# A change to a kernel

A Trainium2 kernel in raw Bass. Each change is traced through the code before it is run; then its result is given, and at the end why.

## The inputs

The reference program's inputs, by name, type and shape:

~~~text
x: float32 [16, 128, 160, 160]
L0_conv_proj_w: float32 [64, 128]
L0_conv_dw1_w3: float32 [64, 1, 3, 3]
L0_conv_dw1_b3: float32 [64]
L0_conv_dw1_w5: float32 [64, 1, 5, 5]
L0_conv_dw1_b5: float32 [64]
L0_conv_dw2_w7: float32 [64, 1, 7, 7]
L0_conv_dw2_b7: float32 [64]
L0_conv_dw2_w9: float32 [64, 1, 9, 9]
L0_conv_dw2_b9: float32 [64]
L0_conv_dw2_w11: float32 [64, 1, 11, 11]
L0_conv_dw2_b11: float32 [64]
L0_conv_att1_w: float32 [2, 64]
L0_conv_att1_b: float32 [2]
L0_conv_att2_w: float32 [3, 64]
L0_conv_att2_b: float32 [3]
L0_conv_sp_w: float32 [2, 2, 7, 7]
L0_conv_sp_b: float32 [2]
~~~

## The kernel

This version passes the check below. Parts that the changes do not touch are left out, as marked.

~~~python
from contextlib import ExitStack
import concourse.bass as bass
from concourse import mybir
ALU = mybir.AluOpType
ACT = mybir.ActivationFunctionType
AX = mybir.AxisListType
F32 = mybir.dt.float32
I32 = mybir.dt.int32
H = W = 160
PIX = H * W
C, C2 = 128, 64
K1 = (3, 5)
K2 = (7, 9, 11)
Q1 = 4
RIN1, ROUT1 = 32, 28
NB1 = 6
T1 = W // Q1
TO1 = T1 + 1
N1 = NB1 * TO1
J1 = 11
WB1 = 8 * RIN1
G = 4
NG = C2 // G
WH = W // 2
FW = 16
NF = WH // FW
NFS = NB1 * NF
XCR = 3
MAPS_AFTER = 8
RR, CC = 6, 10
PB = RR * CC
BR, BK = 9, 6
NPHS = (5, 4)
SL = 270
SLO = 243
TY, TJ = 23, 20
WS2 = 360
SHIFTS = ((0, 0), (-1, 0), (1, 0), (0, 1), (-1, 1), (1, 1))
NT = 27
NU2 = 5
ROWS2 = 18
NU1 = 16
PX1 = 80
SPB = 40
W1B = 5
MEAN_STEPS, ROUTE_STEPS = 17, 30
EARLY = 6
STEPS2 = 9 * NU2
AFTER = {pair: [] for pair in range(C2 // 2)}
for _u, _pair in zip(range(EARLY, NU1), (0, 3, 6, 9, 12, 15, 18, 21, 24, 27)):
    AFTER[_pair].append(("f1", _u))
AFTER[3].insert(0, ("gt", 0))
for _c in range((STEPS2 + 1) // 2):
    AFTER[4 + _c - (_c + 1) // 5].append(("f2", _c))
AFTER_LAST = {pair: [] for pair in range(C2 // 2)}
AFTER_LAST[0] = [("gt", 0), ("f1", 0)]
for _c in range((STEPS2 + 1) // 2):
    AFTER_LAST[1 + _c].append(("f2", _c))
for _u in range(1, NU1):
    AFTER_LAST[2 * _u].append(("f1", _u))
def conv_block(nc, x, proj_w, w1, b1, w2, b2, att1_w, att1_b, att2_w, att2_b, sp_w, sp_b, out):
    B = x.shape[0]
    ctx = ExitStack()
    with ctx:
        def sb(name, shape, dt=F32):
            return ctx.enter_context(nc.sbuf_tensor(name, shape, dt))
        def sem(name):
            return ctx.enter_context(nc.semaphore(name))
        def dram(name, shape, dt=F32):
            return nc.dram_tensor(name, shape, dt).ap()
        pad1_d = dram("pad1_d", (2 * C2 * J1, 64))
        padsp_d = dram("padsp_d", (28, 128))
        band1_d = dram("band1_d", (RIN1, 2, C2, J1 * 32))
        bandsp_d = dram("bandsp_d", (48, 28, 64))
        tab2_d = dram("tab2_d", (3, C2, TJ, TY * CC))
        w2_d = dram("w2_d", (3, 64, C2, WS2))
        bias_d = dram("bias_d", (2, C2))
        nat_d = dram("nat_d", (B, H, W, C2))
        strip_d = dram("strip_d", (3, BK, 54, 30 * C2))
        map1_d = dram("map1_d", (B, 2, 168, W))
        map2_d = dram("map2_d", (B, 2, 168, W))
        gate_d = dram("gate_d", (B, 168, W))
        X = sb("X", [128, NB1, TO1, C2])
        L = sb("L", [128, SL * C2])
# ... lines 85 to 91 stand in the diff
        binf = [RA[:, 2880 + 1080 * q:2880 + 1080 * q + 1080] for q in range(2)]
        xc = [RA[:, 512 * q:512 * q + 512] for q in range(XCR)]
        Mt = RA[0:NT, 1536:3696].rearrange("p (m z) -> p m z", m=2)
        nat1 = RA[:, 1536:2496]
        m1 = RA[:, 3696:4336].rearrange("p (b w) -> p b w", b=4)
        XE = Xf[:, 2624:10144]
        at = [[t[0:PX1, 1280 * q:1280 * q + 1280].rearrange("p (r j c) -> p r j c", r=2, j=10) for q in range(2)] for t in (RA, XE)]
        pr = [[t[0:PX1, 2560 + 1280 * q:2560 + 1280 * q + 1280] for q in range(2)] for t in (RA, XE)]
        xf = [RE[:, 0:ROWS2 * W], RO[:, 0:ROWS2 * W]]
        MM = sb("MM", [128, 1464])
        w1t = [t.rearrange("p (c z) -> p c z", c=2) for t in [RE[:, 2880 + 704 * j:2880 + 704 * j + 704] for j in range(3)]
               + [MM[:, 704 * j:704 * j + 704] for j in range(2)]]
        xa = [[t[:, 800 * q:800 * q + 800] for q in range(3)] for t in (RX[:, 13120:15520], XE[:, 5120:7520])]
        sg = RO[64:64 + SPB, 0:1280].rearrange("p (o n) -> p o n", o=2)
        Gt = RO[0:NT, 0:1080]
        Gp = RO[0:NT, 1080:2232].rearrange("p (f z) -> p f z", f=9)
        Lc = L[:, :].rearrange("p (n c) -> p n c", c=C2)
        ident = sb("ident", [128, 128])
        wsp = sb("wsp", [128, 7, 128])
        minc = sb("minc", [128, 4, W + 6])
        M1 = MM[:, 0:492].rearrange("p (m z) -> p m z", m=2)
        M2 = MM[:, 492:978].rearrange("p (m z) -> p m z", m=2)
        M2a = MM[:, 978:1464].rearrange("p (m z) -> p m z", m=2)
        mask = sb("mask", [32, 18])
        G1 = sb("G1", [PX1, NU1, 2, 10])
        G2s = sb("G2s", [128, SL])
        wn1 = sb("wn1", [C2, 34])
        projt = sb("projt", [C, C2])
        a1t = sb("a1t", [C2, 2])
        a2t = sb("a2t", [C2, 3])
        b1n = sb("b1n", [C2, 2])
        b2n = sb("b2n", [C2, 3])
        attb = sb("attb", [1, 5])
        spbt = sb("spbt", [128, 2])
        bias1 = sb("bias1", [128, C2])
        part = sb("part", [128, NB1, 6])
        stats = sb("stats", [128, 5, 5])
        psx = sb("psx", [C2, 5, 5])
        srow = sb("srow", [C2, 5, 5])
        swin = sb("swin", [C2, 5, 5])
        wmul = sb("wmul", [C2, 25 + 9])
        pooled = sb("pooled", [C2, 3])
        lg = sb("lg", [1, 32])
        idx = sb("idx", [1, 4], I32)
        tab2 = L[0:C2, 0:3 * TJ * TY * CC].rearrange("p (v j y u) -> p v j y u", v=3, j=TJ, y=TY)
        pad2 = L[0:C2, 13800:13800 + 3 * TY * 29].rearrange("p (v y z) -> p v y z", v=3, y=TY)
        pad1 = L[0:C2, 15801:15801 + 2 * J1 * 64].rearrange("p (v j z) -> p v j z", v=2, j=J1)
        padsp = RA[0:1, 0:28 * 128].rearrange("p (r z) -> p r z", z=128)
        btile = RA[0:C2, 3584:3584 + 3 * WS2].rearrange("p (v z) -> p v z", v=3)
        spw = RA[0:1, 4664:4664 + 196]
        wnat = RS[0:C2, 0:285]
        psA = [ctx.enter_context(nc.psum_tensor(f"psA{i}", [128, 512], F32)) for i in range(2)]
        psB = [ctx.enter_context(nc.psum_tensor(f"psB{i}", [128, 512], F32)) for i in range(2)]
        psC = [ctx.enter_context(nc.psum_tensor(f"psC{i}", [128, 512], F32)) for i in range(4)]
        waits_met = sem("waits_met")
        s_wnat = sem("s_wnat")
        s_memset = sem("s_memset")
        s_zeroed = sem("s_zeroed")
        s_pad = sem("s_pad")
        pad1_stored = sem("pad1_stored")
        pads_stored = sem("pads_stored")
        tab2_stored = sem("tab2_stored")
        s_band1 = sem("s_band1")
        s_band = sem("s_band")
        s_tables = sem("s_tables")
        s_wsp = sem("s_wsp")
        s_ones = sem("s_ones")
        pad2_done = sem("pad2_done")
        psum_set = sem("psum_set")
        ident_zero = sem("ident_zero")
        ident_ready = sem("ident_ready")
        x_loaded = [sem(f"x_loaded{i}") for i in range(3)]
        x_zeroed = sem("x_zeroed")
        x_summed = sem("x_summed")
        proj_mm = sem("proj_mm")
        xc_ready = sem("xc_ready")
        turn_mm = sem("turn_mm")
        proj_evac = sem("proj_evac")
        stats_ready = sem("stats_ready")
        stats_mm = sem("stats_mm")
# ... lines 172 to 176 left out
        idx_taken = sem("idx_taken")
        bias_loaded = sem("bias_loaded")
        w1_loaded = [sem(f"w1_loaded{i}") for i in range(W1B)]
        w1_steps = sem("w1_steps")
        w1_ready = sem("w1_ready")
        conv1_mm = sem("conv1_mm")
        conv1_evac = sem("conv1_evac")
        red1_steps = sem("red1_steps")
        nat1_ready = sem("nat1_ready")
        map1_stored = sem("map1_stored")
        att1_stored = sem("att1_stored")
        strip_stored = sem("strip_stored")
        landed = sem("landed")
        w2_loaded = [sem(f"w2_loaded{i}") for i in range(4)]
        w2_doubled = sem("w2_doubled")
        bin_ready = sem("bin_ready")
        conv2_mm = sem("conv2_mm")
        conv2_evac = sem("conv2_evac")
        red2_parts = sem("red2_parts")
        red2_joined = sem("red2_joined")
        red2_steps = sem("red2_steps")
        map2_mm = sem("map2_mm")
        map2_evac = sem("map2_evac")
        map2_stored = sem("map2_stored")
        min_loaded = sem("min_loaded")
        min_steps = sem("min_steps")
        sp_mm = sem("sp_mm")
        sig_done = sem("sig_done")
        gate_sum = sem("gate_sum")
        gate_stored = sem("gate_stored")
        g1_loaded = sem("g1_loaded")
        g2_loaded = sem("g2_loaded")
        g2_spread = sem("g2_spread")
        g2_mm = sem("g2_mm")
        g2_ready = sem("g2_ready")
        att2_gated = sem("att2_gated")
        f2_mm = sem("f2_mm")
        f2_add = sem("f2_add")
        xf_loaded = [sem(f"xf_loaded{i}") for i in range(2)]
        out2_stored = [sem(f"out2_stored{i}") for i in range(2)]
        at_loaded = [sem(f"at_loaded{i}") for i in range(2)]
        xa_loaded = [sem(f"xa_loaded{i}") for i in range(3)]
        pr_ready = sem("pr_ready")
        early_at = [sem(f"early_at{i}") for i in range(2)]
        early_xa = [sem(f"early_xa{i}") for i in range(3)]
        early_stored = [sem(f"early_stored{i}") for i in range(3)]
        f1_mm = sem("f1_mm")
        f1_add = sem("f1_add")
        out1_stored = [sem(f"out1_stored{i}") for i in range(3)]
        X2 = (32 + 32 + 16, 32 + 32)
        NZ = 12
        ST1, SST, LND, MP2 = 16 * 24, 16 * 18, 16 * 24, 16 * 12
        def wait(eng, s, value):
            if isinstance(value, int) and value <= 0:
                return
            eng.wait_ge(s, value)
        def wait_alone(eng, s, value):
            if isinstance(value, int) and value <= 0:
                return
            eng.wait_ge(s, value)
            eng.sem_inc(waits_met)
        def repeat(eng, lo, hi, body, written=0):
            for i in range(lo, min(lo + written, hi)):
                body(i)
            if lo + written < hi:
                with eng.Fori(lo + written, hi) as i:
                    body(i)
        class Turn:
            def __init__(self, s):
                fixed = isinstance(s, int)
                self.s, self.m, self.n, self.k = s, s - 2, s - 3, s - 1
                self.new = not fixed or s < B
                self.two = not fixed or 2 <= s <= B + 1
                self.one = not fixed or 3 <= s <= B + 1
                if fixed and s == B + 1:
                    self.n = B - 1
                self.also = fixed and s == B
                self.after = AFTER_LAST if fixed and s == B + 1 else AFTER
                self.conv2 = not fixed or 1 <= s <= B
                self.next = not fixed or s + 1 < B
# ... lines 257 to 267 stand in the diff
        def view(ap, offset, dims):
            return bass.AP(ap.tensor, ap.offset + offset, [list(ap.ap[0])] + [list(d) for d in dims])
        def wait_x(eng, s, b):
            eng.wait_ge(x_loaded[XBUF[b]], 16 * (XPER[XBUF[b]] * s + XNTH[b]))
        def w1_count(s, pair):
            return 16 * ((7 if pair % W1B < 2 else 6) * s + pair // W1B + 1)
        def begin_of(n):
            return 0 if isinstance(n, int) and n >= B - 2 else EARLY
        def place(n, u):
            return 1 if u < EARLY or (isinstance(n, int) and n >= B - 3) else 0
        def among(lo, hi, ring, q):
            return sum(1 for u in range(lo, hi) if u % ring == q)
        def before(n, ring, q):
            full = 1 if isinstance(n, int) and n == B - 1 else 0
            return among(EARLY, NU1, ring, q) * (n - full) + full * among(0, NU1, ring, q)
        def is_early(n, u):
            return u < begin_of(n)
        def at_wait(eng, n, u):
            q = u % 2
            if is_early(n, u):
                eng.wait_ge(early_at[q], 16 * (among(0, EARLY, 2, q) * n + u // 2 + 1))
            else:
                eng.wait_ge(at_loaded[q], 16 * (before(n, 2, q) + among(begin_of(n), u + 1, 2, q)))
        def xa_wait(eng, n, u):
            q = u % 3
            if is_early(n, u):
                eng.wait_ge(early_xa[q], 32 * (among(0, EARLY, 3, q) * n + u // 3 + 1))
            else:
                eng.wait_ge(xa_loaded[q], 32 * (before(n, 3, q) + among(begin_of(n), u + 1, 3, q)))
        def xf_count(m, u):
            return X2[u % 2] * m + (32 * (u // 2 + 1) if u < 4 else 80)
        def row_groups(r):
            return ((0, 48), (48, 6 if r == 0 else 5))
        block = ctx.enter_context(nc.Block())
        @block.sync
        def _(sp):
            sp.dma_start(xbuf[2][:, :, :], x[0, :, 2 * ROUT1 - 2:2 * ROUT1 + 30, :]).then_inc(x_loaded[2], 16)
            with nc.allow_non_contiguous_dma(reason="small weights, once"):
                o = 0
                for n, w in enumerate((*w1, *w2)):
                    kk = w.shape[2] * w.shape[3]
                    src = w.rearrange("c a h w -> c (a h w)")
                    sp.dma_start(wnat[:, o:o + kk], src).then_inc(s_wnat, 16)
                    if n < 2:
                        sp.dma_start(wn1[:, o:o + kk], src).then_inc(s_wnat, 16)
                    o += kk
                sp.dma_start(spw[:, :], bass.AP(sp_w.tensor, sp_w.offset, [[196, 1], [1, 196]])).then_inc(s_wnat, 16)
                sp.dma_start(projt[:, :], proj_w.rearrange("o c -> c o")).then_inc(s_wnat, 16)
                sp.dma_start(a1t[:, :], att1_w.rearrange("o c -> c o")).then_inc(s_wnat, 16)
                sp.dma_start(a2t[:, :], att2_w.rearrange("o c -> c o")).then_inc(s_wnat, 16)
                for v in range(2):
                    sp.dma_start(b1n[:, v:v + 1], bass.AP(b1[v].tensor, 0, [[1, C2], [1, 1]])).then_inc(s_wnat, 16)
                for v in range(3):
                    sp.dma_start(b2n[:, v:v + 1], bass.AP(b2[v].tensor, 0, [[1, C2], [1, 1]])).then_inc(s_wnat, 16)
                sp.dma_start(attb[:, 0:2], bass.AP(att1_b.tensor, 0, [[2, 1], [1, 2]])).then_inc(s_wnat, 16)
                sp.dma_start(attb[:, 2:5], bass.AP(att2_b.tensor, 0, [[3, 1], [1, 3]])).then_inc(s_wnat, 16)
                sp.dma_start(spbt[:, :], bass.AP(sp_b.tensor, 0, [[0, 128], [1, 2]])).then_inc(s_wnat, 16)
                for v in range(2):
                    sp.dma_start(bias_d[v:v + 1, :], bass.AP(b1[v].tensor, 0, [[C2, 1], [1, C2]])).then_inc(s_wnat, 16)
            def expand(band, pad, rows, n, width, done):
                sp.dma_start(bass.AP(band.tensor, 0, [[width, n], [n * width, rows], [1, width]]),
                             bass.AP(pad.tensor, width - 1, [[2 * width, n], [-1, rows], [1, width]])).then_inc(done, 16)
            sp.wait_ge(pad1_stored, 16)
            expand(band1_d, pad1_d, RIN1, 2 * C2 * J1, 32, s_band1)
            sp.wait_ge(pads_stored, 16 * 5)
            expand(bandsp_d, padsp_d, 48, 28, 64, s_band)
            sp.wait_ge(s_band, 16)
            sp.wait_ge(s_memset, 2)
            for i in range(2):
                sp.dma_start(wsp[64 * i:64 * i + 48, :, :].rearrange("p k (o z) -> p (k o) z", o=2),
                             bandsp_d[:, 14 * i:14 * i + 14, :]).then_inc(s_wsp, 16)
            sp.wait_ge(tab2_stored, 16)
            for v in range(3):
                for rr in range(RR):
                    for dc in range(2):
                        src = bass.AP(tab2_d.tensor, (v * C2 * TJ + CC * dc) * TY * CC + (5 - rr) * CC,
                                      [[TY * CC, CC], [TJ * TY * CC, C2], [1, 180]])
                        sp.dma_start(w2_d[v, CC * rr:CC * rr + CC, :, 180 * dc:180 * dc + 180], src).then_inc(s_tables, 16)
            def store_map2(m):
                for mm in range(2):
# ... lines 348 to 370 left out
            def load_xf(m, u):
                for par in range(2 if u < 4 else 1):
                    n = min(ROWS2, H - 36 * u - 18 * par)
                    sp.dma_start(xf[u % 2][64 * par:64 * par + 64, 0:n * W],
                                 x[m, C2:C, 36 * u + 18 * par:36 * u + 18 * par + n, :].rearrange("c h w -> c (h w)")
                                 ).then_inc(xf_loaded[u % 2], 16)
            def store_xf(m, u):
                sp.wait_ge(f2_add, 45 * m + 9 * (u + 1))
                for par in range(2 if u < 4 else 1):
                    n = min(ROWS2, H - 36 * u - 18 * par)
                    sp.dma_start(out[m, C2:C, 36 * u + 18 * par:36 * u + 18 * par + n, :].rearrange("c h w -> c (h w)"),
                                 xf[u % 2][64 * par:64 * par + 64, 0:n * W]).then_inc(out2_stored[u % 2], 16)
            def load_gate(m):
                wait_alone(sp, gate_sum, m + 1)
                sp.dma_start(gate_d[m, 0:H, :].rearrange("(b i) w -> i b w", i=SPB),
                             sg[:, 0, :].rearrange("p (b w) -> p b w", w=W)).then_inc(gate_stored, 16)
                wait_alone(sp, gate_stored, 16 * (m + 1))
                for cg in range(2):
                    for k in range(3):
                        n = 10 if (cg, k) == (1, 2) else 30
                        src = bass.AP(gate_d.tensor, m * (168 * W) + 90 * cg + 30 * k, [[18 * W, BR], [W, 18], [1, n]])
                        dst = Gt[k:NT:3, 540 * cg:540 * cg + 540].rearrange("p (r j) -> p r j", j=30)[:, :, 0:n]
                        sp.dma_start(dst, src).then_inc(g2_loaded, 16)
            def land(s, bc):
                for p, po, r, lo, hi in ((0, 0, 0, 0, 192), (1, 0, 0, 192, 320), (1, 128, 1, 0, 64), (2, 0, 1, 64, 256)):
                    src = bass.AP(strip_d.tensor, (p * BK + bc) * 54 * 1920 + po, [[192, PB], [6 * 1920, BR], [1, hi - lo]])
                    sp.dma_start(Lc[64 * r:64 * r + PB].rearrange("p (n f) c -> p n (f c)", f=5)[:, BR * bc:BR * bc + BR, lo:hi],
                                 src).then_inc(landed, 16)
            def store_att1(s):
                wait_alone(sp, conv1_evac, 32 * (s + 1))
                for b in range(NB1):
                    n = min(ROUT1, H - ROUT1 * b)
                    for k in range(Q1):
                        t0, j = (1 if k < 2 else 0), (k + 2) % 4
                        dst = bass.AP(nat_d.tensor, s * (PIX * C2) + (ROUT1 * b * W + j) * C2, [[W * C2, n], [Q1 * C2, T1], [1, C2]])
                        sp.dma_start(dst, X[32 * k:32 * k + n, b, t0:t0 + T1, :]).then_inc(att1_stored, 16)
            def load_x2(s):
                sp.dma_start(xsb[2][:, :, :], x[s, :, 2 * ROUT1 - 2:2 * ROUT1 + 30, :]).then_inc(x_loaded[2], 16)
            def early_load_at(m, u):
                sp.dma_start(at[1][u % 2].rearrange("p r j c -> p r (j c)"),
                             bass.AP(nat_d.tensor, m * (PIX * C2) + u * (10 * W * C2), [[10 * C2, PX1], [5 * W * C2, 2], [1, 640]])
                             ).then_inc(early_at[u % 2], 16)
            def early_load_xa(m, u):
                for k in range(2):
                    src = bass.AP(x.tensor, m * (C * PIX) + u * (10 * W) + 5 * W * k, [[PIX, C2], [1, 800]])
                    sp.dma_start(xa[1][u % 3][64 * k:64 * k + 64, :], src).then_inc(early_xa[u % 3], 16)
            def early_store(m, u):
                wait_alone(sp, f1_add, 32 * m + 2 * u + 2)
                for k in range(2):
                    dst = bass.AP(out.tensor, m * (C * PIX) + u * (10 * W) + 5 * W * k, [[PIX, C2], [1, 800]])
                    sp.dma_start(dst, xa[1][u % 3][64 * k:64 * k + 64, :]).then_inc(early_stored[u % 3], 16)
            def begin_early(m):
                for u in range(2):
                    early_load_at(m, u)
                for u in range(3):
                    early_load_xa(m, u)
            def early_pieces(m):
                for u in range(EARLY):
                    if u + 2 < EARLY:
                        wait_alone(sp, pr_ready, 16 * m + u + 1)
                        early_load_at(m, u + 2)
                    early_store(m, u)
                    if u >= 1 and u + 2 < EARLY:
                        q = (u + 2) % 3
                        wait_alone(sp, early_stored[q], 32 * (among(0, EARLY, 3, q) * m + (u - 1) // 3 + 1))
                        early_load_xa(m, u + 2)
            def make_strips(s):
                wait_alone(sp, landed, LND * s)
                if isinstance(s, int) and s == 0:
                    sp.wait_ge(s_zeroed, 16 * NZ)
                for p in range(3):
                    for p0, n in row_groups(p):
                        d0 = p * BK * 54 * 1920 + p0 * 1920
                        f0 = s * (PIX * C2) + (p + 3 * p0) * W * C2
                        for do, fo, strips, run in ((54 * 1920, 15 * C2, 4, 1920), (15 * C2, 0, 1, 960), (5 * 54 * 1920, 135 * C2, 1, 1600)):
                            mid = [[54 * 1920, strips]] if strips > 1 else []
                            mid2 = [[1920, strips]] if strips > 1 else []
                            sp.dma_start(bass.AP(strip_d.tensor, d0 + do, [[1920, n]] + mid + [[1, run]]),
                                         bass.AP(nat_d.tensor, f0 + fo, [[3 * W * C2, n]] + mid2 + [[1, run]])).then_inc(strip_stored, 16)
            def load_g1(m):
                wait_alone(sp, pr_ready, 16 * m)
                sp.dma_start(G1[:, :, :, :].rearrange("p u r j -> p (u r) j"),
                             bass.AP(gate_d.tensor, m * (168 * W), [[10, PX1], [800, 32], [1, 10]])).then_inc(g1_loaded, 16)
            def turn(t):
                s, m = t.s, t.m
# ... lines 456 to 463 stand in the diff
                        load_g1(m)
                    if t.conv2:
                        wait_alone(sp, strip_stored, SST * s)
                    for u in range(NU2):
                        store_xf(m, u)
                        if t.conv2:
                            land(s - 1, u)
                        if u < 3:
                            wait_alone(sp, out2_stored[u % 2], xf_count(m, u))
                            load_xf(m, u + 2)
                    if t.conv2:
                        land(s - 1, 5)
                elif t.conv2:
                    sp.wait_ge(s_ones, 1)
                    wait_alone(sp, strip_stored, SST * s)
                    for bc in range(BK):
                        land(s - 1, bc)
                if t.new:
                    store_att1(s)
                if t.two and (t.new or t.conv2):
                    load_g1(m)
                if t.new:
                    wait_alone(sp, att1_stored, ST1 * (s + 1))
                    wait_alone(sp, red1_steps, s + 1)
                    if t.early:
                        begin_early(m)
                    if t.next:
                        load_x2(s + 1)
                    if t.early:
                        early_pieces(m)
                    make_strips(s)
            samples(sp, turn)
            for q in range(2):
                sp.wait_ge(out2_stored[q], X2[q] * B)
            sp.wait_ge(s_tables, 16 * 36)
            sp.wait_ge(g1_loaded, 16 * B)
            for q in range(3):
                sp.wait_ge(early_stored[q], 32 * among(0, EARLY, 3, q) * (B - 2))
        @block.gpsimd
        def _(pool):
# ... lines 504 to 510 stand in the diff
            nc.gpsimd.memset(G2s[:, :], 1.0).then_inc(s_memset, 1)
            pool.wait_ge(ident_zero, 1)
            nc.gpsimd.affine_select(ident[:, :], ident[:, :], [[-1, 128]], ALU.not_equal, 1.0, base=0,
                                    channel_multiplier=1).then_inc(ident_ready, 1)
            pool.wait_ge(s_memset, 2)
            nc.gpsimd.affine_select(mask[:, 16:18], mask[:, 16:18], [[0, 2]], ALU.is_ge, 0.0, base=23,
                                    channel_multiplier=-1).then_inc(s_memset, 1)
            pool.wait_ge(s_memset, 3)
            pool.wait_ge(ident_ready, 1)
# ... lines 520 to 531 stand in the diff
                    wait_alone(pool, proj_mm, NF * (NB1 * s + done))
            def load_x(s, b):
                free_x(s, b)
                lo, hi = max(0, ROUT1 * b - 2), min(H, ROUT1 * b + 30)
                i0 = lo - (ROUT1 * b - 2)
                pool.dma_start(xsb[b][:, i0:i0 + hi - lo, :], x[s, :, lo:hi, :]).then_inc(x_loaded[XBUF[b]], 16)
            def zero_rows(s, b):
                free_x(s, b)
                rows = slice(0, 2) if b == 0 else slice(H - (ROUT1 * b - 2), RIN1)
                nc.gpsimd.memset(xsb[b][:, rows, :], 0.0).then_inc(x_zeroed, 1)
                wait_alone(pool, x_zeroed, 2 * s + (1 if b == 0 else 2))
            load_x(0, 0)
            load_x(0, 1)
            def zero(dst, parts, times, n):
                pool.dma_start(dst, view(minc[0:parts, :, :], 0, [[0, times], [1, n]])).then_inc(s_zeroed, 16)
            sd = strip_d.tensor
            for half in range(2):
                zero(bass.AP(sd, 480 * half, [[1920, 54], [BK * 54 * 1920, 3], [1, 480]]), 54, 3, 480)
            zero(bass.AP(sd, 5 * 54 * 1920 + 1600, [[1920, 54], [BK * 54 * 1920, 3], [1, 320]]), 54, 3, 320)
            for p in range(1, 3):
                zero(bass.AP(sd, ((p * BK + 1) * 54 + 53) * 1920, [[54 * 1920, 4], [480, 4], [1, 480]]), 4, 4, 480)
            zero(bass.AP(sd, (BK * 54 + 53) * 1920 + 960, [[BK * 54 * 1920, 2], [480, 2], [1, 480]]), 2, 2, 480)
            zero(bass.AP(sd, ((BK + 5) * 54 + 53) * 1920, [[BK * 54 * 1920, 2], [400, 4], [1, 400]]), 2, 4, 400)
            for md in (map1_d, map2_d):
                zero(bass.AP(md.tensor, 0, [[168 * W, 2 * B], [240, 2], [1, 240]]), 2 * B, 2, 240)
                zero(bass.AP(md.tensor, 163 * W, [[168 * W, 2 * B], [400, 2], [1, 400]]), 2 * B, 2, 400)
            zero(bass.AP(gate_d.tensor, 160 * W, [[168 * W, B], [640, 2], [1, 640]]), B, 2, 640)
            def set_ones():
                pool.wait_ge(tab2_stored, 16)
                nc.gpsimd.memset(L[:, :], 1.0).then_inc(s_ones, 1)
                pool.wait_ge(s_ones, 1)
            def double_w2(k, h, j):
                wait_alone(pool, w2_loaded[j], 16 * (k * 8 + h + 1))
                nc.gpsimd.tensor_copy(w2t[j][64:128, :, :], w2t[j][0:64, :, :]).then_inc(w2_doubled, 1)
            def store_map1(s):
                wait_alone(pool, nat1_ready, s + 1)
                for m in range(2):
                    v = nat1[64 + 32 * m:64 + 32 * m + 28, :].rearrange("p (b w) -> p b w", w=W)
                    d = map1_d[s, m, 3:3 + 140, :].rearrange("(b i) w -> i b w", i=ROUT1)
                    pool.dma_start(d, v[:, 0:5, :]).then_inc(map1_stored, 16)
                    pool.dma_start(map1_d[s, m, 143:163, :], v[0:20, 5, :]).then_inc(map1_stored, 16)
            def load_at(n, u):
                pool.dma_start(at[place(n, u)][u % 2].rearrange("p r j c -> p r (j c)"),
                               bass.AP(nat_d.tensor, n * (PIX * C2) + u * (10 * W * C2), [[10 * C2, PX1], [5 * W * C2, 2], [1, 640]])
                               ).then_inc(at_loaded[u % 2], 16)
            def load_xa(n, u):
                for k in range(2):
                    src = bass.AP(x.tensor, n * (C * PIX) + u * (10 * W) + 5 * W * k, [[PIX, C2], [1, 800]])
                    pool.dma_start(xa[place(n, u)][u % 3][64 * k:64 * k + 64, :], src).then_inc(xa_loaded[u % 3], 16)
            def store_xa(n, u):
                wait_alone(pool, f1_add, 32 * n + 2 * u + 2)
                for k in range(2):
                    dst = bass.AP(out.tensor, n * (C * PIX) + u * (10 * W) + 5 * W * k, [[PIX, C2], [1, 800]])
                    pool.dma_start(dst, xa[place(n, u)][u % 3][64 * k:64 * k + 64, :]).then_inc(out1_stored[u % 3], 16)
            def begin1(t, n):
                s, m, u0 = t.s, t.m, begin_of(n)
                wait_alone(pool, f1_mm, 32 * n + 2 * u0)
                if place(n, u0):
                    pool.wait_ge(att1_stored, ST1 * B)
                    pool.wait_ge(red1_steps, B)
                    for q in range(3):
                        pool.wait_ge(early_stored[q], 32 * among(0, EARLY, 3, q) * (B - 2))
                else:
                    wait_alone(pool, map1_stored, 64 * s)
                    wait_alone(pool, turn_mm, NFS * (s + 1))
                    wait_alone(pool, x_summed, NB1 * (s + 1))
                    wait_alone(pool, min_steps, 3 * (m + 1))
                for u in range(u0, u0 + 2):
                    load_at(n, u)
                for u in range(u0, u0 + 2):
                    wait_alone(pool, out1_stored[u % 3], 32 * before(n, 3, u % 3))
                    load_xa(n, u)
            def piece1(n, u):
                if u < NU1 - 2:
                    wait_alone(pool, pr_ready, 16 * n + u + 1)
                    load_at(n, u + 2)
                    q = (u + 2) % 3
                    wait_alone(pool, out1_stored[q], 32 * (before(n, 3, q) + among(begin_of(n), u + 2, 3, q)))
                    load_xa(n, u + 2)
                store_xa(n, u)
            def turn(t):
                s, n, k = t.s, t.n, t.k
                if t.new:
                    for b in range(3, NB1):
                        if b == NB1 - 1:
                            zero_rows(s, b)
                        load_x(s, b)
                if isinstance(s, int) and s == 0:
                    set_ones()
                if t.one:
                    begin1(t, n)
                    for u in range(begin_of(n), NU1):
# ... lines 624 to 636 stand in the diff
                        piece1(n + 1, g)
                        if g < NG - 2:
                            for p in range(2):
                                double_w2(k, (g + 2) // 2, 2 * (g % 2) + p)
                elif t.conv2:
                    def pairs(h):
                        for j in range(4):
                            double_w2(k, h, j)
                    repeat(pool, 1, 8, pairs)
                if t.conv2:
                    wait_alone(pool, w2_doubled, 32 * (k + 1))
                if t.new:
                    store_map1(s)
            samples(pool, turn)
            for q in range(3):
                pool.wait_ge(out1_stored[q], 32 * (before(B - 1, 3, q) + among(0, NU1, 3, q)))
            pool.wait_ge(map1_stored, 64 * B)
            pool.wait_ge(s_zeroed, 16 * NZ)
        @block.scalar
        def _(act):
            act.wait_ge(s_pad, 1)
            act.dma_start(pad1_d.rearrange("(v c j) z -> c v (j z)", v=2, c=C2),
                          pad1.rearrange("p v j z -> p v (j z)")).then_inc(pad1_stored, 16)
            act.wait_ge(s_pad, 3)
            act.dma_start(padsp_d.rearrange("(a r) z -> a r z", a=1), padsp).then_inc(pads_stored, 16)
            for r in range(PB, 64):
                act.dma_start(w2_d[:, r, :, :].rearrange("v c z -> c v z"), btile).then_inc(pads_stored, 16)
            act.wait_ge(s_pad, 4)
            act.dma_start(tab2_d.rearrange("v c j z -> c v (j z)"), tab2.rearrange("p v j y u -> p v (j y u)")).then_inc(tab2_stored, 16)
            def drain(s, f, n):
                act.wait_ge(proj_mm, n + 1)
                wait(act, turn_mm, n - XCR + 1)
                nc.scalar.activation(xc[f % XCR], psA[f % 2][:, :], ACT.Identity).then_inc(xc_ready, 1)
            def evac_proj(s, f, n):
                b, k = divmod(f, NF)
                act.wait_ge(turn_mm, n + 1)
                dst = X[:, b, 0:T1, :].rearrange("p (v t) c -> p t v c", v=2)[:, 4 * k:4 * k + 4, :, :]
                nc.scalar.activation(dst, psB[f % 2][:, :].rearrange("p (t v c) -> p t v c", t=4, v=2),
                                     ACT.Identity).then_inc(proj_evac, 1)
            def project(s):
                n0 = NFS * s
                if isinstance(s, int) and s == 0:
                    act.wait_ge(pads_stored, 16 * 5)
                drain(s, 0, n0)
                wait_alone(act, red1_steps, s)
                wait_alone(act, att1_stored, ST1 * s)
                for f in range(1, NFS):
                    if f == NF + 1:
                        for q in range(3):
                            wait_alone(act, early_stored[q], 32 * among(0, EARLY, 3, q) * (s - 2))
                    if f == 4 * NF + 1:
                        wait_alone(act, x_summed, NB1 * s + 3)
                    drain(s, f, n0 + f)
                    evac_proj(s, f - 1, n0 + f - 1)
                evac_proj(s, NFS - 1, n0 + NFS - 1)
            def load_w1(pair, v1):
                act.dma_start(w1t[pair % W1B][0:32, :, :].rearrange("p c z -> p (c z)"),
                              band1_d[:, v1, 2 * pair:2 * pair + 2, :].rearrange("p c z -> p (c z)")).then_inc(w1_loaded[pair % W1B], 16)
            def widen_w1(s, pair):
                t = w1t[pair % W1B]
                wait_alone(act, w1_loaded[pair % W1B], w1_count(s, pair))
                nc.scalar.activation(t[32:64, :, 32:352], t[0:32, :, 0:320], ACT.Identity).then_inc(w1_steps, 1)
            def double_w1(s, pair):
                t = w1t[pair % W1B]
                wait_alone(act, w1_steps, 32 * s + pair + 1)
                nc.scalar.activation(t[64:128, :, 96:352], t[0:64, :, 32:288], ACT.Identity).then_inc(w1_ready, 1)
            def evac_conv1(s, pair):
                for ch in range(2):
                    c = 2 * pair + ch
                    ins = nc.scalar.activation(X[:, :, :, c:c + 1].rearrange("p b t c -> p (b t c)"),
                                               psA[pair % 2][:, ch * N1:(ch + 1) * N1], ACT.Identity, bias=bias1[:, c:c + 1])
                ins.then_inc(conv1_evac, 1)
            def sigmoids(m):
                wait_alone(act, out2_stored[1], X2[1] * m)
                wait_alone(act, x_summed, NB1 * min(m + 3, B) if isinstance(m, int) else NB1 * (m + 3))
                for hf in range(2):
                    act.wait_ge(sp_mm, 2 * m + hf + 1)
                    for o in range(2):
                        ins = nc.scalar.activation(sg[:, o, 320 * hf:320 * hf + 320], psB[hf][64 * o:64 * o + SPB, 0:320],
                                                   ACT.Sigmoid, bias=spbt[64 * o:64 * o + SPB, o:o + 1])
# ... lines 717 to 732 left out
            def turn(t):
                s, m, n, k = t.s, t.m, t.n, t.k
                if t.new:
# ... lines 736 to 738 left out
                if t.new:
# ... lines 740 to 753 left out
                for g in range(NG):
                    if t.new:
                        for pair in (2 * g, 2 * g + 1):
                            wait_alone(act, conv1_mm, s * 32 + pair + 1)
# ... lines 758 to 764 left out
                    if g == NG - 2 and t.conv2:
# ... lines 766 to 772 left out
                        last = 2 if t.new else 1
# ... lines 774 to 794 left out
        def _(pe):
            pe.wait_ge(s_wnat, 16 * 21)
            def project(s, b, k):
                n = (s * NB1 + b) * NF + k
                if k == 0:
                    wait_x(pe, s, b)
                    if b == 0 or b == NB1 - 1:
                        pe.wait_ge(x_zeroed, 2 * s + (1 if b == 0 else 2))
# ... lines 803 to 807 left out
                ins.then_inc(proj_mm, 1)
            def turn_x(s, b, k):
                f = b * NF + k
# ... lines 811 to 826 left out
            def project_all(t):
# ... lines 828 to 831 left out
                fills = [(b, k) for b in range(NB1) for k in range(NF)]
# ... lines 833 to 856 left out
            def conv1(s, pair):
# ... lines 858 to 867 left out
                ins.then_inc(conv1_mm, 1)
# ... lines 869 to 905 left out
            def conv2(k, g, q, h):
                wait_alone(pe, bin_ready, 16 * k + g + 1)
                src = binf[q].rearrange("p (c f k b) -> p c f k b", c=G, f=5, k=BK)
                for p in range(2):
                    wait_alone(pe, w2_doubled, 32 * k + 4 * h + 2 * q + p + 1)
# ... lines 911 to 926 left out
            def turn(t):
                s, m, n, k = t.s, t.m, t.n, t.k
                if t.new:
# ... lines 930 to 942 left out
                for pair in range(C2 // 2):
                    if t.new:
# ... lines 945 to 963 left out
                if t.conv2:
# ... lines 965 to 975 left out
                    elif t.early:
# ... lines 977 to 989 left out
        def _(dve):
# ... lines 991 to 1024 left out
            def take_x(s, b):
                wait_x(dve, s, b)
                own = slice(2, 2 + (ROUT1 if b < NB1 - 1 else H - ROUT1 * (NB1 - 1)))
                xs = xsb[b]
                if b == 0 or b == NB1 - 1:
                    dve.wait_ge(x_zeroed, 2 * s + (1 if b == 0 else 2))
# ... lines 1031 to 1036 left out
                nc.vector.tensor_reduce(part[:, b, 0:1], xs[:, own, :], AX.XY, ALU.add).then_inc(x_summed, 1)
            def stats_total(s):
                dve.wait_ge(x_summed, NB1 * (s + 1))
# ... lines 1040 to 1100 left out
            def spread1(s):
                dve.wait_ge(red1_steps, s + 1)
                wait_alone(dve, map1_stored, 64 * s)
                for m in range(2):
                    a = M1[:, m, :].rearrange("p (b t) -> p b t", t=TO1)
                    d = nat1[64 + 32 * m:64 + 32 * m + ROUT1, :].rearrange("p (b t k) -> p b t k", b=NB1, k=Q1)
# ... lines 1107 to 1215 left out
            def turn(t):
# ... lines 1217 to 1219 left out
                if t.new:
                    for b in range(2, NB1 - 1):
# ... lines 1222 to 1224 left out
                if t.new:
                    take_x(s, NB1 - 1)
# ... lines 1227 to 1231 left out
                if t.one and (t.new or t.conv2):
# ... lines 1233 to 1235 left out
                for pair in range(C2 // 2):
                    for what, u in t.after[pair]:
# ... lines 1238 to 1241 left out
                        if what != "f1" and t.two:
                            if what == "gt":
# ... lines 1244 to 1246 left out
                                if not t.new and not t.conv2:
# ... lines 1248 to 1253 left out
                if t.new:
                    reduce1(s)
                if t.next:
# ... lines 1257 to 1269 left out
                elif t.early:
# ... lines 1271 to 1285 left out
                elif t.conv2:
# ... lines 1287 to 1289 left out
                if t.new:
# ... lines 1291 to 1318 left out
~~~

## The check

Each version is built for the chip and then run in the instruction-level simulator with its race detector on. The run must end, and the outputs must be finite and agree with the reference within bounds. A version can fail by a data race, a semaphore race, a deadlock, NaN or inf, wrong values, a read of memory that it has not written, or a refusal by the build. The simulator fills memory that was never written with NaN and refuses most reads of bytes that still belong to an earlier tile.

## Change 1, to the kernel above

~~~diff
--- before.py
+++ after.py
@@ -85,7 +85,7 @@
         RX = sb("RX", [128, 15680])
         RA, RE, RO, RS = RX[:, 0:5120], RX[:, 5120:10240], RX[:, 10240:15360], RX[:, 15360:15680]
         Xf = X[:, :, :, :].rearrange("p b t c -> p (b t c)")
-        xbuf = [t.rearrange("p (i w) -> p i w", w=W) for t in (RE, RO, Xf[:, 10496:15616])]
+        xbuf = [t.rearrange("p (i w) -> p i w", w=W) for t in (RO, RE, Xf[:, 10496:15616])]
         XBUF, XNTH, XPER = (0, 1, 2, 0, 1, 0), (1, 1, 1, 2, 2, 3), (3, 2, 1)
         xsb = [xbuf[q] for q in XBUF]
         w2t = [RA[:, 720 * j:720 * j + 720].rearrange("p (c z) -> p c z", c=2) for j in range(4)]
@@ -257,11 +257,7 @@
                 self.first = 1 if fixed and s <= 1 else 0
                 self.early = self.two and self.new
         def samples(eng, body):
-            for s in range(4):
-                body(Turn(s))
-            with eng.Fori(4, B - 1) as s:
-                body(Turn(s))
-            for s in range(B - 1, B + 2):
+            for s in range(B + 2):
                 body(Turn(s))
         def neg_step(ap, count):
             return bass.AP(ap.tensor, ap.offset, [list(ap.ap[0]), [-1, count]])
@@ -456,8 +452,11 @@
                 if t.two:
                     store_map2(m)
                     load_maps(m)
+                    if t.new:
+                        wait_alone(sp, x_summed, NB1 * s + NB1 - 1)
+                        wait_alone(sp, proj_mm, NF * (NB1 * s + NB1 - 1))
+                    load_xf(m, 0)
                     load_gate(m)
-                    load_xf(m, 0)
                     wait_alone(sp, g2_mm, m + 1)
                     load_xf(m, 1)
                     if not t.new and not t.conv2:
@@ -504,7 +503,7 @@
             nc.gpsimd.memset(L[0:C2, 13800:17280], 0.0)
             nc.gpsimd.memset(RA[0:C2, 0:4664], 0.0).then_inc(s_memset, 1)
             nc.gpsimd.memset(minc[:, :, :], 0.0)
-            nc.gpsimd.memset(RE[:, 0:2 * W], 0.0).then_inc(x_zeroed, 1)
+            nc.gpsimd.memset(RO[:, 0:2 * W], 0.0).then_inc(x_zeroed, 1)
             nc.gpsimd.memset(ident[:, :], 0.0).then_inc(ident_zero, 1)
             nc.gpsimd.memset(wsp[:, :, :], 0.0)
             nc.gpsimd.memset(mask[:, :], 1.0)
@@ -520,12 +519,14 @@
             pool.wait_ge(x_zeroed, 1)
             def free_x(s, b):
                 if b == 0:
-                    wait_alone(pool, conv1_mm, 32 * s)
-                    wait_alone(pool, out2_stored[0], X2[0] * (s - 2))
-                elif b == 1:
+                    wait_alone(pool, x_summed, NB1 * s)
+                    wait_alone(pool, proj_mm, NF * NB1 * s)
                     wait_alone(pool, out2_stored[1], X2[1] * (s - 2))
                     for q in range(3):
                         wait_alone(pool, out1_stored[q], 32 * before(s - 3, 3, q))
+                elif b == 1:
+                    wait_alone(pool, conv1_mm, 32 * s)
+                    wait_alone(pool, out2_stored[0], X2[0] * (s - 2))
                 else:
                     done = {3: 1, 4: 2, 5: 4}[b]
                     wait_alone(pool, x_summed, NB1 * s + done)
@@ -624,13 +625,14 @@
                         piece1(n, u)
                 if t.also:
                     begin1(t, n + 1)
+                if t.next:
+                    wait_alone(pool, w2_doubled, 32 * k)
+                    zero_rows(s + 1, 0)
+                    load_x(s + 1, 0)
                 if t.conv2:
                     for j in range(4):
                         double_w2(k, 0, j)
-                    wait_alone(pool, w2_doubled, 32 * k + 4)
                 if t.next:
-                    zero_rows(s + 1, 0)
-                    load_x(s + 1, 0)
                     load_x(s + 1, 1)
                 if t.also:
                     for g in range(NG):
~~~

### Trace

1. Hunks in order.
- xbuf: blocks 0, 3, 5 move from RE to RO and blocks 1, 4 from RO to RE. Block 2 stays in X.
- `samples`: the Fori over 4..B-2 becomes a Python loop, so every `Turn` has fixed s.
- sync: `load_xf(m, 0)` (RE cols 0..2879) moves ahead of `load_gate(m)`, with new waits on x_summed and proj_mm when `t.new`.
- gpsimd start: the first zeroing of two rows goes to RO.
- `free_x`: the waits of b=0 and b=1 are exchanged, and b=0 gains x_summed and proj_mm.
- gpsimd turn: block 0 of s+1 is loaded before the doublings of h=0. `w2_doubled >= 32*k+4` goes and `w2_doubled >= 32*k` comes.

2. Overlays. RE also holds xf[0] (cols 0..2879) and w1t[0..2] (2880..4991). RO also holds xf[1] (0..2879), sg, Gt and Gp (all below col 2232). `RX[:, 13120:15520]` is RO from col 2880 plus part of RS, so xa[0] lies there. A 32x160 x block fills all 5120 columns of either one.

3. Unrolling. For s=4..B-2, n=s-3 is at most B-5, so `begin_of` gives EARLY, `place` gives 0 for u>=6, and `full` is 0, as a symbolic n gave. `also` is true only at s=B, and `AFTER_LAST` only at B+1. `min(m + 3, B)` is s+1 in the middle. The values match the loop's. Printed code has no instruction limit to compare with the longer streams.

4. Start. `memset(RO[:, 0:2 * W])` zeroes rows 0 and 1 of block 0, now in RO, and increments x_zeroed to 1. `load_x(0, 0)` writes rows 2..31. Both names agree, so no row is read unwritten.

5. Does block 0 of s+1 overwrite RO too early? `free_x(s+1, 0)` waits x_summed 6(s+1) and proj_mm NF*6(s+1), so block 5 of s has been read by both readers. `out2_stored[1] >= 64*(s-1)` covers xf[1] of m=s-2: u=1 and u=3 each store 32, 64 per sample. sg, Gt and Gp of that m precede it, because `load_xf(m, 1)` follows the gate_stored wait and `g2_mm >= m+1`. For xa, `before(s-2)` counts every sample through n=s-3, the one just handled. At s=0 the x waits are 6 and 30 and the rest vanish. At s=3 the out1 wait covers n=0. At s=B-2, the last with `next`, n=B-5 is covered. The overwrite is closed by these waits.

6. Blocks 3 and 5 in RO: `done = {3: 1, 4: 2, 5: 4}` waits for blocks 0 and 3 respectively. Block 4 in RE waits for two blocks, so block 1 is done. The buffer indices are unchanged, so the x_loaded counts stay 3, 2 and 1 per sample. The count for block 0 of s+1 cannot rise while a reader waits for block 5 of s, because x_summed and proj_mm order it.

7. Block 1 of s+1 in RE waits `conv1_mm >= 32*(s+1)` and `out2_stored[0] >= 80*(s-1)`. These cover w1t of sample s and xf[0] of m=s-2. Block 4's readers finished under the waits pool met for block 0 earlier. These are the waits RE had as block 0's home.

8. `load_xf(m, 0)` on new turns. RE last held block 4. The waits `NB1*s + 5` and `NF*(NB1*s + 5)` say blocks 0..4 are summed and projected, given block order. The printed DVE loop takes 2..4 and then `NB1 - 1`. Does the store of xf[0] of m-1 still read RE? Block 1 of s was loaded only after `out2_stored[0] >= 80*(s-2)`, which is 80*m. That load precedes its sum, and sync waits for the sum. w1t starts at col 2880, disjoint.

9. On s=B and B+1 there is no x block and the new waits are skipped. `store_xf(m-1, 4)` read RE in the previous turn, and `xf_count` stops at u=2, so its final 16 is waited for by no printed line before `load_xf(m, 0)`. The Trainium skill (DMA: Bandwidth & Descriptors) says DMAs on one queue are not ordered by it. In the passing version `load_gate` stood between, yet its printed waits are gate_sum and gate_stored, and the printed start of `sigmoids` waits only for `out2_stored[1]`. The ordering wait may lie in omitted lines: store_map2 and load_maps, which still precede the load, or the gate path, which no longer does. This stays an open risk.

10. RO in the next turn: `sigmoids` writes sg over what is now block 5 instead of 4. It waits for x_summed 6(s+1), all sums. For projection, ACT's `drain` waits `proj_mm` up to NFS*(s+1) inside `project(s)`. The exact placing of `sigmoids` in the turn is omitted. pool's begin1 waits `turn_mm >= NFS*(s+1)` and all sums before xa goes into RO.

11. Deadlock? pool now waits for out2_stored[1] before doubling h=0. That store needs f2_add 45m+36, in DVE's pair loop; c=22, the last f2, comes at pair 22. PE's conv2, the consumer of the doublings, stands after the pair loop. Printed conv1 and f2 lines need no doubling of this turn. f1's last piece is at pair 27, and pool has issued those loads before. Sync's new waits need blocks 3 and 4, loaded at the start of pool's turn, and block 2, loaded the turn before. No cycle shows.

12. Removed `32*k + 4`: the four doublings write separate w2t tiles in RA, and the x loads touch RO and RE only. conv2 waits on exact doubling counts, and the turn ends with `w2_doubled >= 32*(k+1)`. The new `32*k` repeats the previous turn's end. x_zeroed still alternates block 0, block 5, so 2s+1 and 2s+2 keep their meaning.

13. Weighing. The riskiest new access is the early write of block 0 into RO, closed by `out2_stored[1]`, `out1_stored`, `x_summed` and `proj_mm` in `free_x`. Step 9 is the remaining doubt, a possible data race on the tail turns. The printed lines show no certain fault, so the forecast is a pass, with a data race as the likeliest alternative.

Verdict before the run: it passes the check (chance of passing: 66 in 100).

### Result

The version passed the check. It also gave the right result on a Trainium2 chip.

## Why change 1 passed

A near version failed with a data race:

~~~text
RaceCondition: Single-core race (core 0)
WRITE(RX) without proper synchronization with prior op WRITE(RX) that updates x_loaded0 to 48, but this WRITE only waited on x_loaded0 >= 32. The prior op is SDMA packets on SWDGE queue 0 (qPoolDynamic) engines 0,1,2,3,4,5,6,7,8,9,10,11,12,13,14,15 (#16 on engine 0).
Prior Instruction I-3384 :  PL DMACopy out=[dt.float32@RX_set+10240:[[15680, 128], [1, 3520]]] in=[dt.float32@in_x_dram_set+22080:[[25600, 128], [1, 3520]]] queue=qPoolDynamic mode=Copy oob_is_err=True cce_op=AluOpType.bypass single_packet=False ant_dge_precooked=False  update:S[x_loaded0]+=16
[cut]
~~~

From that version to this one:

~~~diff
--- before.py
+++ after.py
@@ -520,4 +520,6 @@
             def free_x(s, b):
                 if b == 0:
+                    wait_alone(pool, x_summed, NB1 * s)
+                    wait_alone(pool, proj_mm, NF * NB1 * s)
                     wait_alone(pool, out2_stored[1], X2[1] * (s - 2))
                     for q in range(3):
~~~

Blocks 0, 3 and 5 now share RO, so block 0 of s+1 overwrites block 5 of s. Pool issues it in turn s, ahead of the h=0 doublings; in turn 0 only `set_ones` stands between it and block 5's load. The rule comes from the code and the Trainium skill's DMA page: issue order on Pool's queue does not order the writes of two DMAs, so something must prove that block 5 has landed and been read.

In `free_x(1, 0)` the waits on `out2_stored[1]` (64*(1-2)) and `out1_stored` (a count for n = -2) are negative and skipped. In turn 0 `wait_alone(pool, w2_doubled, 32 * k)` has k = -1 and is skipped too. Only `x_summed >= 6` and `proj_mm >= 30` remain; the readers behind them wait for `x_loaded[0]` at 48.

The near version lacks exactly these two lines. Its message names the prior write: RX+10240, 3520 columns, from x offset 22080 = 138*160, which is the 22 rows of block 5 of sample 0. The later write had seen only 32, likely through the wait for four sums before block 5's load. The cut message does not name it; it is likely the memset of `zero_rows(1, 0)` or the load of block 0.

In the kernel before the change, block 0 in RE waited `conv1_mm >= 32*s`, 32 here.

The passing version also ran correctly on the chip. The near version on the chip: not run.

The trace in hindsight. The forecast was right, and step 5 decided it: "At s=0 the x waits are 6 and 30 and the rest vanish" is the very case in which the near version fails. Step 6 gave the reason through the x_loaded counts. One label is false: step 10 says "RO in the next turn", but `m + 3` is s+1, so `sigmoids` in turn s waits for the sums of the same turn s. Step 9's "waits only for `out2_stored[1]`" leaves out the `x_summed` wait that step 10 names; that wait does not cover the tail store in question. Recounting the remaining numbers (64, 80, 45m+36, pairs 22 and 27, 32*k) finds them right. Steps 9, 10 and 11 rest partly on left-out lines. For step 9's open race on the tail turns, the simulator run found no race there.

To carry over. When buffers are swapped and a reload is moved earlier, evaluate every wait before it at the first sample: waits with a negative target vanish, and one that remains must prove that the last earlier load into the buffer landed and was read.
